# Window gather by three accumulated bf16 matmuls over 42 rows, with the per-step order of PE, ScalarE and VectorE rearranged to match

A Trainium2 kernel in raw Bass, reviewed for correctness before it was run.

## The reference

~~~python
import numpy as np
import jax
import jax.numpy as jnp
def _softmax(x, axis=-1):
    return jax.nn.softmax(x, axis=axis)
def _gelu(x):
    return jax.nn.gelu(x, approximate=True)
def _silu(x):
    return jax.nn.silu(x)
def _sigmoid(x):
    return jax.nn.sigmoid(x)
def _layernorm(x, axis=-1, eps=1e-05):
    m = jnp.mean(x, axis=axis, keepdims=True)
    v = jnp.var(x, axis=axis, keepdims=True)
    return (x - m) / jnp.sqrt(v + eps)
def _scatter_add(tgt, idx, src, axis=0):
    return tgt.at[idx].add(src)
def _segment_sum(src, seg, n):
    return jax.ops.segment_sum(src, seg, n)
kernel_name = 'mk_gnn_resnorm_d1_gnn_r32_1c1727'
def setup_inputs(seed: int=0):
    np.random.seed(seed)
    _w = jnp.asarray
    def _rec_inputs():
        import jax
        import jax.numpy as jnp
        _gk = jax.random.key(seed)
        x = -0.001812 + 1 * jax.random.normal(jax.random.fold_in(_gk, 1), (3125, 32), jnp.float32)
        _s = jax.random.randint(jax.random.fold_in(_gk, 2), (25000,), 0, 3125, jnp.int32)
        _d = jax.random.randint(jax.random.fold_in(_gk, 3), (25000,), 0, 3125, jnp.int32)
        _loop = jnp.arange(3125, dtype=jnp.int32)
        src = jnp.concatenate([_s, _d, _loop])
        dst = jnp.concatenate([_d, _s, _loop])
        _o = jnp.argsort(dst, stable=True)
        src = src[_o]
        dst = dst[_o]
        edge_attr_10 = jax.random.uniform(jax.random.fold_in(_gk, 12), (53125, 10), jnp.float32, 0.0, 0.999998)
        edge_attr_3 = 0.00158508 + 0.999651 * jax.random.normal(jax.random.fold_in(_gk, 13), (53125, 3), jnp.float32)
        edge_weight = jax.random.uniform(jax.random.fold_in(_gk, 14), (53125,), jnp.float32, 0.0, 0.999997)
        return (x, src, dst, edge_attr_10, edge_attr_3, edge_weight)
    x, src, dst, edge_attr_10, edge_attr_3, edge_weight = _rec_inputs()
    def _L0_gnn_setup():
        import jax, jax.numpy as jnp
        import numpy as np
        SQRT3 = 3.0 ** 0.5
        def _mlp(emb, w1, w2):
            h = jax.nn.relu(emb @ w1 / jnp.sqrt(jnp.float32(w1.shape[0])))
            return h @ w2 / jnp.sqrt(jnp.float32(w2.shape[0]))
        key = jax.random.key(seed)
        ks = jax.random.split(key, 10)
        N, E = (10000, 5000)
        x = jax.random.normal(ks[0], (N, 32), jnp.float32)
        edge_src = jax.random.randint(ks[1], (E,), 0, N)
        edge_dst = jax.random.randint(ks[2], (E,), 0, N)
        edge_vec = jax.random.normal(ks[3], (E, 3), jnp.float32)
        emb = jax.random.uniform(ks[4], (E, 10), jnp.float32)
        norm = jax.random.uniform(ks[5], (E,), jnp.float32)
        fc1_w1 = jax.random.normal(ks[6], (10, 16), jnp.float32)
        fc1_w2 = jax.random.normal(ks[7], (16, 512), jnp.float32)
        fc2_w1 = jax.random.normal(ks[8], (10, 16), jnp.float32)
        fc2_w2 = jax.random.normal(ks[9], (16, 384), jnp.float32)
        return dict(x=x, edge_src=edge_src, edge_dst=edge_dst, edge_vec=edge_vec, emb=emb, norm=norm, num_nodes=N, fc1_w1=fc1_w1, fc1_w2=fc1_w2, fc2_w1=fc2_w1, fc2_w2=fc2_w2)
    _L0_gnn_all = _L0_gnn_setup()
    _L0_gnn_in = {k: v for k, v in _L0_gnn_all.items() if k in ('fc1_w1', 'fc1_w2', 'fc2_w1', 'fc2_w2')}
    del _L0_gnn_all
    return {'x': x, 'src': src, 'dst': dst, 'edge_attr_10': edge_attr_10, 'edge_attr_3': edge_attr_3, 'edge_weight': edge_weight, 'L0_gnn_fc1_w1': _L0_gnn_in['fc1_w1'], 'L0_gnn_fc1_w2': _L0_gnn_in['fc1_w2'], 'L0_gnn_fc2_w1': _L0_gnn_in['fc2_w1'], 'L0_gnn_fc2_w2': _L0_gnn_in['fc2_w2']}
def reference(x, src, dst, edge_attr_10, edge_attr_3, edge_weight, L0_gnn_fc1_w1, L0_gnn_fc1_w2, L0_gnn_fc2_w1, L0_gnn_fc2_w2):
    import jax
    import jax.numpy as jnp
    def _L0_gnn_ref(x, edge_src, edge_dst, edge_vec, emb, norm, num_nodes, fc1_w1, fc1_w2, fc2_w1, fc2_w2):
        import jax, jax.numpy as jnp
        import numpy as np
        SQRT3 = 3.0 ** 0.5
        def _mlp(emb, w1, w2):
            h = jax.nn.relu(emb @ w1 / jnp.sqrt(jnp.float32(w1.shape[0])))
            return h @ w2 / jnp.sqrt(jnp.float32(w2.shape[0]))
        E = edge_vec.shape[0]
        r = edge_vec / jnp.linalg.norm(edge_vec, axis=1, keepdims=True)
        sh1 = SQRT3 * r
        xs, xd = (x[edge_src], x[edge_dst])
        s1 = jnp.concatenate([xs[:, :8], xd[:, :8]], axis=1)
        v1 = jnp.concatenate([xs[:, 8:].reshape(E, 8, 3), xd[:, 8:].reshape(E, 8, 3)], axis=1)
        w = _mlp(emb, fc1_w1, fc1_w2)
        Wss = w[:, 0:128].reshape(E, 16, 8)
        Wvv = w[:, 128:256].reshape(E, 16, 8)
        Wsv = w[:, 256:384].reshape(E, 16, 8)
        Wvs = w[:, 384:512].reshape(E, 16, 8)
        a1 = 1.0 / jnp.sqrt(32.0)
        vdot1 = jnp.einsum('euk,ek->eu', v1, sh1) / SQRT3
        s_t = a1 * (jnp.einsum('eu,euw->ew', s1, Wss) + jnp.einsum('eu,euw->ew', vdot1, Wvv))
        v_t = a1 * (jnp.einsum('eu,euw->ew', s1, Wsv)[:, :, None] * sh1[:, None, :] + jnp.einsum('euk,euw->ewk', v1, Wvs))
        w2 = _mlp(emb, fc2_w1, fc2_w2)
        Ass = w2[:, 0:64].reshape(E, 8, 8)
        Avv = w2[:, 64:128].reshape(E, 8, 8)
        Bss = w2[:, 128:192].reshape(E, 8, 8)
        Bvv = w2[:, 192:256].reshape(E, 8, 8)
        Csv = w2[:, 256:320].reshape(E, 8, 8)
        Cvs = w2[:, 320:384].reshape(E, 8, 8)
        a2 = 1.0 / jnp.sqrt(16.0)
        vdot2 = jnp.einsum('euk,ek->eu', v_t, sh1) / SQRT3
        scal = a2 * (jnp.einsum('eu,euw->ew', s_t, Ass) + jnp.einsum('eu,euw->ew', vdot2, Avv))
        gates = a2 * (jnp.einsum('eu,euw->ew', s_t, Bss) + jnp.einsum('eu,euw->ew', vdot2, Bvv))
        vecs = a2 * (jnp.einsum('eu,euw->ew', s_t, Csv)[:, :, None] * sh1[:, None, :] + jnp.einsum('euk,euw->ewk', v_t, Cvs))
        edge_out = jnp.concatenate([jnp.tanh(scal), (vecs * jnp.tanh(gates)[:, :, None]).reshape(E, 24)], axis=1)
        edge_out = edge_out * norm[:, None]
        return jax.ops.segment_sum(edge_out, edge_dst, num_segments=num_nodes)
    x = _layernorm(x + _L0_gnn_ref(x, src, dst, edge_attr_3, edge_attr_10, edge_weight, 3125, L0_gnn_fc1_w1, L0_gnn_fc1_w2, L0_gnn_fc2_w1, L0_gnn_fc2_w2), axis=-1)
    return x
_drawn_inputs = setup_inputs
def setup_inputs(seed=0):
    import zlib
    import numpy as np
    out = dict(_drawn_inputs(seed))
    spreads = {}
    factors = {}
    for name, (base, spread) in spreads.items():
        noise = np.random.default_rng([zlib.crc32(name.encode()), seed]).standard_normal(out[name].shape)
        drawn = base * np.exp(spread * noise) if base else spread * noise
        out[name] = jnp.asarray(drawn.astype(out[name].dtype))
    for name, factor in factors.items():
        out[name] = (out[name] * factor).astype(out[name].dtype)
    return out
~~~

## The kernel before

This version passed the check below.

Parts that the change does not touch are left out, as marked.

~~~python
import math
from contextlib import ExitStack
import concourse.bass as bass
from concourse import mybir
F32 = mybir.dt.float32
BF16 = mybir.dt.bfloat16
I32 = mybir.dt.int32
ALU = mybir.AluOpType
ACT = mybir.ActivationFunctionType
AX = mybir.AxisListType
N = 3125
E = 53125
D = 32
TE = 128
T = 4
BE = TE * T
NB = -(-E // BE)
EP = NB * BE
TILES = NB * T
WIN = 42
PARTS = 3
WK = PARTS * WIN
OH = 10
P = 125
NT = N // P
OC = 40
HID = 10
SB = 12
SUPERS = -(-NB // SB)
CHUNK = 32 * NT
CA = 16
TA = CA * T
HALVES = ((0, 13), (13, NT))
SQRT3 = math.sqrt(3.0)
EPS = 1e-5
def program(nc, xp, xt, src_t, dst_t, base_t, bases_row, emb, vec_t, wgt, w1, w2a, w2b, out):
    ctx = ExitStack()
    with ctx:
        def sb(name, shape, dt=F32):
            return ctx.enter_context(nc.sbuf_tensor(name, shape, dt))
        def sem(name):
            return ctx.enter_context(nc.semaphore(name))
        ident = sb("ident", [128, 128])
        ident_h = sb("ident_h", [128, 128], BF16)
        ones = sb("ones", [128, 1])
        warm = sb("warm", [128, 1])
        warmed = sb("warmed", [128, 1])
        iota_i = sb("iota_i", [128, P], I32)
        iota = sb("iota", [128, P])
        rank_i = sb("rank_i", [128, PARTS, WIN], I32)
        rank = sb("rank", [128, WK], BF16)
        strip_sum = sb("strip_sum", [128, D])
        sel_w = sb("sel_w", [128, 8])
        sel_g = sb("sel_g", [128, 4, 8])
        of_group = sb("of_group", [128, 4])
        of_part = sb("of_part", [128, 4])
        sum_m = sb("sum_m", [128, 4, 8])
        rep_m = sb("rep_m", [128, 4, 16, 8], BF16)
        less = [sb(f"less{n}", [128, 128], BF16) for n in range(2)]
        w_first = sb("w_first", [96, 2, 128], BF16)
        w_f = sb("w_f", [128, 128])
        w_z = sb("w_z", [128, 2, D])
        no_rows = sb("no_rows", [WIN, PARTS, D], BF16)
        src_i = sb("src_i", [128, TILES], I32)
        dst_i = sb("dst_i", [128, TILES], I32)
        dst_f = sb("dst_f", [128, TILES])
        base_i = sb("base_i", [128, NB], I32)
        base_f = sb("base_f", [128, NB])
        bases = sb("bases", [1, NB], I32)
        place = sb("place", [128, TILES], BF16)
        wgt_s = sb("wgt_s", [128, TILES])
        r4 = sb("r4", [128, TILES, 4])
        ext = sb("ext", [128, 1])
        misfits = sb("misfits", [1, 1], I32)
        e_dram = nc.dram_tensor("e_dram", (PARTS, NB * HID, BE), BF16, kind="Internal").ap()
        x_dram = nc.dram_tensor("x_dram", (PARTS, N + WIN, D), BF16, kind="Internal").ap()
        xs_r = [sb(f"xs{n}", [128, T, D]) for n in range(4)]
        window_r = [sb(f"window{n}", [WK, D], BF16) for n in range(3)]
        oh_r = [sb(f"oh{n}", [128, T, WK], BF16) for n in range(OH)]
        oht_r = [sb(f"oht{n}", [WK, BE], BF16) for n in range(2)]
        emb_r = [sb(f"emb{n}", [96, BE], BF16) for n in range(3)]
        e_in = sb("e_in", [SB * HID, BE])
        e_rest = sb("e_rest", [SB * HID, BE])
        e_part = sb("e_part", [SB * HID, PARTS, BE], BF16)
        fe_r = [sb(f"fe{n}", [128, T, 4, 32]) for n in range(2)]
        along = sb("along", [128, T, 3, 16])
        pair = sb("pair", [128, T, 16])
        f_r = [sb(f"f{n}", [128, BE]) for n in range(2)]
        h1_r = [sb(f"h1_{n}", [128, BE]) for n in range(2)]
        h2_r = [sb(f"h2_{n}", [128, BE]) for n in range(3)]
        p_s = sb("p_s", [128, 4, BE])
# ... lines 92 to 103 left out
        at = [20 * T * OC]
        def early(rows, size):
            first = at[0]
            at[0] += size
            assert at[0] <= NB * T * OC
            return late[0:rows, first:first + size]
        xt_s = early(P, NT * D).rearrange("p (m c) -> p m c", m=NT)
        x_rest = early(P, NT * D).rearrange("p (m c) -> p m c", m=NT)
        x_part = early(P, PARTS * NT * D // 2).bitcast(BF16).rearrange("p (n m c) -> p n m c", n=PARTS, m=NT)
        vt = early(128, 3 * TILES).rearrange("p (e k) -> p e k", k=3)
        n2_t = early(128, TILES)
        nrm_t = early(128, TILES)
        inv_t = early(128, TILES)
        tmp_t = early(128, TILES)
        place_f = early(128, TILES)
        bad = early(128, TILES)
        w1_s = early(96, 2 * 128).rearrange("p (n c) -> p n c", n=2)
        w1_mid = early(96, 128).bitcast(BF16).rearrange("p (n c) -> p n c", n=2)
        w2a_s = early(128, 2 * 128).rearrange("p (n c) -> p n c", n=2)
        xd = sb("xd", [128, T, D])
# ... lines 124 to 129 left out
        sq = sb("sq", [128, NT, D])
        st = sb("st", [128, 6, NT])
        ps = ctx.enter_context(nc.psum_tensor("ps", [128, 8, 512], F32))
        f_ps = ps[:, 4, :]
        s2_ps = ps[:, 5, :]
        h1_ps = ps[:, 5, :]
        rows_ps = ps[:, 4, 0:T * D].rearrange("p (t d) -> p t d", t=T)
        h2_ps = ps[:, 6, :]
        v_ps = ps[:, 7, :]
        node_ps = ps[:, 6, 0:WIN]
        oht_ps = ps[0:WK, 6, :].bitcast(BF16)[:, 0:BE]
        e_ps = ps[:, 7, :].rearrange("p (t g c) -> p t g c", t=T, g=4)
        src_loaded = sem("src_loaded")
        xt_loaded = sem("xt_loaded")
        vect_loaded = sem("vect_loaded")
        dst_loaded = sem("dst_loaded")
        bases_loaded = sem("bases_loaded")
# ... lines 147 to 228 left out
        STEPS = range(-5, NB + 6)
        @block.sync
        def _(sp):
            def load_window(m):
                if m >= 3:
                    sp.wait_ge(rows_done, m - 2)
                base = sp.value_load(bases[0:1, m:m + 1], min_val=0, max_val=N - 1)
                sp.dma_start(window_r[m % 3][:], x_dram[:, bass.ds(base, WIN), :]).then_inc(window_loaded[m % 3], 16)
            def load_emb(m):
                sp.wait_ge(e_stored, 16 * (m // SB + 1))
                if m >= 3:
                    sp.wait_ge(h2_done, m - 2)
                for first in (0, 32, 64):
                    sp.dma_start(emb_r[m % 3][first:first + PARTS * HID], e_dram[:, m * HID:m * HID + HID, :]
                                 ).then_inc(emb_loaded[m % 3], 16)
            def load_super(q):
                rows = min(SB, NB - SB * q) * HID
                if q >= 1:
                    sp.wait_ge(e_part_ready, PARTS * q)
                sp.dma_start(e_in[0:rows], emb[SB * HID * q:SB * HID * q + rows, :]).then_inc(e_loaded, 16)
            def store_super(q):
                rows = min(SB, NB - SB * q) * HID
                sp.wait_ge(e_part_ready, PARTS * (q + 1))
                sp.dma_start(e_dram[:, SB * HID * q:SB * HID * q + rows, :].rearrange("n r e -> r n e"), e_part[0:rows]
                             ).then_inc(e_stored, 16)
            sp.dma_start(src_i[:, 0:TA], src_t[:, 0:TA]).then_inc(src_loaded, 16)
            sp.dma_start(xt_s, xp.rearrange("(p m) c -> p m c", p=P)).then_inc(xt_loaded, 16)
            load_super(0)
            sp.dma_start(bases[:], bases_row).then_inc(bases_loaded, 16)
            sp.dma_start(w1_s, w1).then_inc(weights_loaded, 16)
            sp.dma_start(w2a_s, w2a).then_inc(weights_loaded, 16)
            sp.dma_start(w_z[:].rearrange("p n c -> p (n c)"), w2b).then_inc(weights_loaded, 16)
            sp.wait_ge(zeroed, 1)
            sp.dma_start(x_dram[:, N:N + WIN, :].rearrange("n m c -> m n c"), no_rows[:]).then_inc(x_stored, 16)
            for n in range(PARTS):
                sp.wait_ge(x_part_ready, n + 1)
                sp.dma_start(x_dram[n, 0:N, :].rearrange("(p m) c -> p m c", p=P), x_part[:, n, :, :]).then_inc(x_stored, 16)
            sp.wait_ge(bases_loaded, 16)
            sp.wait_ge(x_stored, 64)
            load_window(0)
            load_window(1)
            sp.wait_ge(emb_zeroed, 3)
            load_emb(0)
            load_window(2)
            load_emb(1)
# ... lines 274 to 294 left out
        def _(pool):
# ... lines 296 to 316 left out
            def rest_of_emb(q, n):
                rows = min(SB, NB - SB * q) * HID
                pool.wait_ge(e_part_ready, PARTS * q + n + 1)
                if n == 0:
                    nc.gpsimd.tensor_tensor(e_rest[0:rows], e_in[0:rows], e_part[0:rows, 0, :], ALU.subtract
# ... lines 322 to 330 left out
            def directions(m):
# ... lines 332 to 338 left out
                if m == CA:
                    pool.wait_ge(r4_ready, 2)
                nc.gpsimd.tensor_tensor(along[:], fe[:, :, 1:4, 0:16], r, ALU.mult).then_inc(fe_step, 1)
                nc.gpsimd.tensor_tensor(fe[:, :, 1:4, 16:32], fe[:, :, 0:1, 0:16].to_broadcast([128, T, 3, 16]), r,
                                        ALU.mult).then_inc(directed, 1)
                pool.wait_ge(fe_step, 2 * m + 1)
                nc.gpsimd.tensor_tensor(pair[:], along[:, :, 0, :], along[:, :, 1, :], ALU.add).then_inc(fe_step, 1)
                pool.wait_ge(fe_step, 2 * m + 2)
                nc.gpsimd.tensor_tensor(fe[:, :, 0, 16:32], pair[:], along[:, :, 2, :], ALU.add).then_inc(along_done, 1)
            nc.gpsimd.memset(no_rows[:], 0.0).then_inc(zeroed, 1)
            nc.gpsimd.memset(ones[:], 1.0).then_inc(pool_consts, 1)
            nc.gpsimd.memset(ident[:], 0.0).then_inc(pool_consts, 1)
            nc.gpsimd.iota(iota_i[:], pattern=[[1, P]], base=0, channel_multiplier=0).then_inc(pool_consts, 1)
            nc.gpsimd.iota(rank_i[:], pattern=[[0, PARTS], [1, WIN]], base=0, channel_multiplier=0).then_inc(pool_consts, 1)
            pool.wait_ge(pool_consts, 4)
            nc.gpsimd.affine_select(out=ident[:], in_=ident[:], compare_op=ALU.not_equal, fill=1.0, base=0,
                                    pattern=[[-1, 128]], channel_multiplier=1).then_inc(pool_consts, 1)
            for n in range(3):
                nc.gpsimd.memset(emb_r[n][:], 0.0).then_inc(emb_zeroed, 1)
            pool.wait_ge(src_loaded, 16)
            gather(0, 0, T)
# ... lines 360 to 400 left out
        def _(act):
            def tanhs(k):
                act.wait_ge(gsc_done, k + 1)
                nc.scalar.activation(eo_all[:, k, :, 0:16], gsc[:], ACT.Tanh).then_inc(tanh_done, 1)
            def copy_oht(m):
                act.wait_ge(oht_turned, m + 1)
                if m >= 2:
                    act.wait_ge(rows_done, m - 1)
                nc.scalar.copy(oht_r[m % 2][:], oht_ps).then_inc(oht_copied, 1)
            def copy_f(m):
                act.wait_ge(f_turned, m + 1)
                if m >= 2:
                    act.wait_ge(g_done, m - 1)
                nc.scalar.copy(f_r[m % 2][:], f_ps).then_inc(f_copied, 1)
            def copy_u(k):
                act.wait_ge(s2_done, k + 1)
                if k >= 2:
                    act.wait_ge(tr_done, k - 1)
                nc.scalar.copy(u_r[k % 2][:], s2_ps).then_inc(u_ready, 1)
            def copy_sources(m):
                act.wait_ge(gathered[m % 4], 16 * T * (m // 4 + 1))
                if m >= 2:
# ... lines 423 to 425 left out
            def copy_rows(m):
                act.wait_ge(rows_done, m + 1)
                if m >= 2:
                    act.wait_ge(f_turned, m - 1)
                nc.scalar.copy(fe_r[m % 2][:, :, :, 8:16], rows_ps.rearrange("p t (g u) -> p t g u", u=8)
                               ).then_inc(rows_copied, 1)
            def copy_one_hot(k):
                act.wait_ge(oh_made, k + 1)
                if k >= 2:
                    act.wait_ge(node_done, k - 1)
                nc.scalar.copy(ohs_r[k % 2][:], oh_r[k % OH][:, :, 0:WIN]).then_inc(ohs_ready, 1)
            def part_of_v(m, n):
                act.wait_ge(s1_step, 3 * m + n + 1)
                nc.scalar.copy(v_s[:], v_ps).then_inc(v_step, 1)
            def hidden_1(m):
                act.wait_ge(h1_done, m + 1)
                if m >= 2:
                    act.wait_ge(p_done, m - 1)
                nc.scalar.activation(h1_r[m % 2][:], h1_ps, ACT.Relu, scale=1.0 / math.sqrt(10.0)).then_inc(h1_ready, 1)
            def hidden_2(m):
                act.wait_ge(h2_done, m + 1)
                if m >= 3:
                    act.wait_ge(z_done, m - 2)
                nc.scalar.activation(h2_r[m % 3][:], h2_ps, ACT.Relu, scale=1.0 / math.sqrt(10.0)).then_inc(h2_ready, 1)
            def part_of_emb(q, n):
# ... lines 451 to 455 left out
                else:
                    act.wait_ge(e_rest_ready, q + 1)
                nc.scalar.copy(e_part[0:rows, n, :], (e_in if n == 0 else e_rest)[0:rows]).then_inc(e_part_ready, 1)
            def later_emb(i):
                if i >= 3 and i % SB == 3 and i // SB + 1 < SUPERS:
# ... lines 461 to 469 left out
            nc.scalar.activation(nrm_t[:, 0:TA], n2_t[:, 0:TA], ACT.Sqrt).then_inc(norm_ready, 1)
            for n in range(PARTS):
                if n == 0:
                    act.wait_ge(xt_loaded, 16)
                else:
                    act.wait_ge(x_rest_ready, n)
                nc.scalar.copy(x_part[:, n, :, :], xt_s if n == 0 else x_rest).then_inc(x_part_ready, 1)
                if n == 0:
                    part_of_emb(0, 0)
            part_of_emb(0, 1)
            act.wait_ge(e_part_ready, PARTS)
            act.dma_start(e_dram[:, 0:SB * HID, :].rearrange("n r e -> r n e"), e_part[0:SB * HID]).then_inc(e_stored, 16)
            for i in STEPS:
                if real(i + 4):
                    copy_oht(i + 4)
                if real(i - 4):
                    copy_one_hot(i - 4)
                if real(i + 3) and i >= 2:
                    copy_sources(i + 3)
                if real(i - 4):
                    tanhs(i - 4)
                if real(i):
                    part_of_v(i, 0)
                if real(i + 1):
                    hidden_1(i + 1)
                if real(i):
                    part_of_v(i, 1)
                if real(i + 1):
                    hidden_2(i + 1)
                if real(i + 3) and i < 2:
                    copy_sources(i + 3)
                if real(i + 3):
                    copy_rows(i + 3)
                if real(i):
                    part_of_v(i, 2)
                if real(i - 1):
                    copy_u(i - 1)
                if real(i + 2):
                    copy_f(i + 2)
                later_emb(i)
                if i == 2:
                    act.wait_ge(n2_ready, 2)
                    nc.scalar.activation(nrm_t[:, TA:TILES], n2_t[:, TA:TILES], ACT.Sqrt).then_inc(norm_ready, 1)
            nc.scalar.activation(warmed[:], warm[:], ACT.Sqrt)
            for n, (first, end) in enumerate(HALVES):
                act.wait_ge(nodes_turned, n + 1)
# ... lines 516 to 522 left out
        def _(dve):
            setup = [0]
            def link(ins):
                setup[0] += 1
                ins.then_inc(setup_step, 1)
                dve.wait_ge(setup_step, setup[0])
            def one_hot(m):
                nc.vector.tensor_tensor(oh_r[m % OH][:], rank[:].unsqueeze(1).to_broadcast([128, T, WK]),
                                        place[:, T * m:T * m + T].unsqueeze(2).to_broadcast([128, T, WK]),
                                        ALU.is_equal).then_inc(oh_made, 1)
            def rest_of_x(n):
                dve.wait_ge(x_part_ready, n + 1)
                nc.vector.tensor_tensor(x_rest, xt_s if n == 0 else x_rest, x_part[:, n, :, :], ALU.subtract).then_inc(x_rest_ready, 1)
            def directions(step, first, end):
                part = slice(first, end)
                if step == 0:
                    dve.wait_ge(vect_loaded, 16 if first == 0 else 32)
                    return nc.vector.tensor_tensor(r4[:, part, 1:4], vt[:, part], vt[:, part], ALU.mult)
                if step == 1:
                    return nc.vector.tensor_reduce(n2_t[:, part], r4[:, part, 1:4], AX.X, ALU.add)
                if step == 2:
                    dve.wait_ge(norm_ready, 1 if first == 0 else 2)
                    return nc.vector.reciprocal(inv_t[:, part], nrm_t[:, part])
                if step == 3:
# ... lines 547 to 553 left out
                return nc.vector.tensor_tensor(r4[:, part, 1:4], vt[:, part],
                                               inv_t[:, part].unsqueeze(2).to_broadcast([128, end - first, 3]), ALU.mult)
            nc.vector.memset(warm[:], 1.0).then_inc(warm_set, 1)
            nc.vector.memset(r4[:, :, 0:1], 1.0).then_inc(setup_step, 1)
            setup[0] += 1
            dve.wait_ge(pool_consts, 5)
            link(nc.vector.tensor_copy(ident_h[:], ident[:]))
            link(nc.vector.tensor_copy(rank[:], rank_i[:].rearrange("p n m -> p (n m)")))
            nc.vector.memset(acc[:], 0.0).then_inc(acc_zeroed, 1)
            link(directions(0, 0, TA))
            directions(1, 0, TA).then_inc(n2_ready, 1)
            for step in range(2, 7):
                link(directions(step, 0, TA))
            directions(7, 0, TA).then_inc(r4_ready, 1)
            rest_of_x(0)
            dve.wait_ge(dst_loaded, 32)
            link(nc.vector.tensor_copy(dst_f[:], dst_i[:]))
            link(nc.vector.tensor_copy(base_f[:], base_i[:]))
            dve.wait_ge(x_rest_ready, 1)
            rest_of_x(1)
            link(nc.vector.tensor_tensor(place_f.rearrange("p (b t) -> p b t", t=T), dst_f[:].rearrange("p (b t) -> p b t", t=T),
                                         base_f[:].unsqueeze(2).to_broadcast([128, NB, T]), ALU.subtract))
            nc.vector.tensor_copy(place[:], place_f).then_inc(place_ready, 1)
            dve.wait_ge(place_ready, 1)
            one_hot(0)
# ... lines 579 to 582 left out
            dve.wait_ge(misfit_sum, 1)
            nc.vector.tensor_copy(misfits[:], ps[0:1, 7, 0:1]).then_inc(misfits_ready, 1)
            nc.vector.tensor_copy(iota[:], iota_i[:]).then_inc(consts_ready, 1)
            link(nc.vector.tensor_reduce(strip_sum[:], ident[:].rearrange("p (g c) -> p c g", g=4), AX.X, ALU.add))
            nc.vector.tensor_scalar(centre[:], strip_sum[:], -1.0 / D, None, ALU.add).then_inc(consts_ready, 1)
            link(nc.vector.tensor_reduce(sel_w[:], ident[:].rearrange("p (j c) -> p c j", j=16), AX.X, ALU.add))
            link(nc.vector.memset(sum_m[:, 3:4, :], 0.0))
            nc.vector.tensor_copy(sum_m[:, 0:3, :], sel_w[:].unsqueeze(1).to_broadcast([128, 3, 8])).then_inc(consts_ready, 1)
            c1, c2 = 0.25 / math.sqrt(32.0), 1.0 / 16.0
            dve.wait_ge(weights_loaded, 48)
# ... lines 593 to 595 left out
            nc.vector.tensor_copy(w_first[32:64], w1_mid[32:64]).then_inc(weights_ready, 1)
            nc.vector.tensor_tensor(w_first[64:96], w1_s[64:96], w1_mid[64:96], ALU.subtract).then_inc(weights_ready, 1)
            link(nc.vector.tensor_scalar(w_f[:], w2a_s[:, 1, :], c1 * SQRT3, None, ALU.mult))
            nc.vector.scalar_tensor_tensor(out=w_f[:], in0=w2a_s[:, 0, :], scalar=c1, in1=w_f[:], op0=ALU.mult,
# ... lines 600 to 609 left out
            for g in range(4):
                link(nc.vector.tensor_scalar(sel_g[:, g, :], sel_w[:], of_group[:, g:g + 1], of_part[:, 0:1], ALU.mult, ALU.mult))
                nc.vector.tensor_copy(rep_m[:, g], sel_g[:, g, :].unsqueeze(1).to_broadcast([128, 16, 8])).then_inc(rep_step, 1)
            def products(m):
                dve.wait_ge(g_done, m + 1)
                dve.wait_ge(h1_ready, m + 1)
                nc.vector.tensor_tensor(p_s[:], ps[:, 0:4, :], h1_r[m % 2][:].unsqueeze(1).to_broadcast([128, 4, BE]),
                                        ALU.mult).then_inc(p_done, 1)
            def base_of(k):
                if k == 0:
                    dve.wait_ge(bases_loaded, 16)
                return dve.value_load(bases[0:1, k:k + 1], min_val=0, max_val=N - 1)
            def accumulate(k, base):
                dve.wait_ge(node_done, k + 1)
                if k == 0:
                    dve.wait_ge(acc_zeroed, 1)
                nodes = acc[:, bass.ds(base, WIN)]
                nc.vector.tensor_tensor(nodes, nodes, node_ps, ALU.add).then_inc(acc_done, 1)
            def gated(k):
                gates = eo_all[:, k, :, 0:16]
# ... lines 630 to 661 left out
                nc.vector.tensor_tensor(gsc[:], m2[:, :, 0, :], m2[:, :, 1, :], ALU.add).then_inc(gsc_done, 1)
            for i in STEPS:
                if i == NB + 4:
                    flag = dve.value_load(misfits[0:1, 0:1], min_val=0, max_val=EP)
                if real(i):
                    products(i)
                if real(i - 5):
                    accumulate(i - 5, base_of(i - 5))
                if real(i - 3):
                    gates(i - 3)
                if real(i - 1):
                    products2(i - 1)
                if real(i - 4):
                    gated(i - 4)
                if real(i - 3):
                    gate_sums(i - 3)
                if real(i - 4):
                    outputs(i - 4)
                if real(i + 5) and i + 5 >= 2:
                    one_hot(i + 5)
                for step, at_step in enumerate((0, 1, 3, 4, 5, 6, 7, 8)):
                    if i == at_step:
                        if step >= 1 and step != 2:
                            dve.wait_ge(r4_step, step if step < 2 else step - 1)
                        ins = directions(step, TA, TILES)
                        if step == 1:
# ... lines 688 to 692 left out
            with dve.If(flag):
                dve.wait_ge(acc_done, NB)
                nc.vector.memset(acc[:], 0.0).then_inc(fb_step, 1)
                dve.wait_ge(fb_step, 1)
                with dve.Fori(0, NB) as i:
                    nc.vector.tensor_copy(dst_w[:], dst_f[:, bass.ds(i * T, T)]).then_inc(fb_step, 1)
                    nc.vector.tensor_copy(eo_s, eo_all[:, bass.ds(i, 1), :, 8:OC].rearrange("p b t d -> p (b t) d")
                                          ).then_inc(fb_step, 1)
                    dve.wait_ge(fb_step, i * (2 + 2 * NT) + 3)
                    dve.sem_inc(fb_turn, 1)
                    with dve.Fori(0, NT) as m:
                        nc.vector.tensor_tensor(oh_w, iota[:].unsqueeze(1).to_broadcast([128, T, P]),
                                                dst_w[:].unsqueeze(2).to_broadcast([128, T, P]), ALU.is_equal).then_inc(fb_oh, 1)
                        dve.wait_ge(fb_oh, i * NT + m + 1)
                        nc.vector.tensor_scalar(dst_w[:], dst_w[:], -float(P), None, ALU.add).then_inc(fb_step, 1)
                        dve.wait_ge(fb_mm, i * NT + m + 1)
                        nodes = acc[0:D, bass.ds(m * P, P)]
                        nc.vector.tensor_tensor(nodes, nodes, ps[0:D, 0, 0:P], ALU.add).then_inc(fb_step, 1)
                        dve.wait_ge(fb_step, i * (2 + 2 * NT) + m * 2 + 5)
                nc.vector.engine_nop().then_inc(sums_ready, 1)
            with dve.Else():
                dve.wait_ge(acc_done, NB)
                nc.vector.engine_nop().then_inc(sums_ready, 1)
            turned = [0]
# ... lines 717 to 745 left out
        def _(pe):
            def turn_one_hot(m):
                pe.wait_ge(oh_made, m + 1)
                if m >= 1:
                    pe.wait_ge(oht_copied, m)
                if m >= 4:
                    pe.wait_ge(h2_ready, m - 3)
                if m >= 9:
                    pe.wait_ge(acc_done, m - 8)
                for t in range(T):
                    last = nc.tensor.transpose(oht_ps[:, TE * t:TE * t + TE], oh_r[m % OH][:, t, :], ident_h[:])
                last.then_inc(oht_turned, 1)
            def turn_features(m):
                pe.wait_ge(along_done, m + 1)
                pe.wait_ge(rows_copied, min(m + 2, NB))
                for t in range(T):
                    last = nc.tensor.transpose(f_ps[:, TE * t:TE * t + TE],
                                               fe_r[m % 2][:, t].rearrange("p g c -> p (g c)"), ident[:])
                last.then_inc(f_turned, 1)
            def sum_1(m):
                pe.wait_ge(p_done, m + 1)
                if m == 0:
# ... lines 768 to 770 left out
                for g in range(4):
                    last = nc.tensor.matmul(v_ps[32 * g:32 * g + 32], sum_m[:].rearrange("p n c -> p (n c)"), p_s[:, g, :],
                                            start=True, stop=True)
                last.then_inc(s1_step, 1)
            def less_part(m, n):
                pe.wait_ge(v_step, 3 * m + n + 1)
                nc.tensor.matmul(v_ps, less[n][:], v_s[:], start=False, stop=True, skip_group_check=True).then_inc(s1_step, 1)
            def sum_2(k):
                pe.wait_ge(z_done, k + 1)
                pe.wait_ge(h1_ready, min(k + 3, NB))
                for g in range(4):
                    last = nc.tensor.matmul(s2_ps[32 * g:32 * g + 32], w_z[:, min(g, 1), :], z_s[:, g, :],
                                            start=True, stop=True)
                last.then_inc(s2_done, 1)
            def over_nodes(k):
                pe.wait_ge(eo_done, k + 1)
                pe.wait_ge(h2_ready, min(k + 6, NB))
                for t in range(T):
                    last = nc.tensor.matmul(node_ps[32 * t:32 * t + 32], eo_all[:, k, t, 8:OC], ohs_r[k % 2][:, t, :],
                                            start=True, stop=True)
                last.then_inc(node_done, 1)
            def repeat(k):
                pe.wait_ge(p_done, min(k + 2, NB))
                pe.wait_ge(v_step, 3 * k + 3)
                for g in range(4):
                    last = nc.tensor.matmul(ps[:, g, :], rep_m[32 * g:32 * g + 32, g].rearrange("p j c -> p (j c)"), v_s[32 * g:32 * g + 32],
                                            start=True, stop=True)
                last.then_inc(rep_done, 1)
            def rows(m):
                pe.wait_ge(window_loaded[m % 3], 16 * (m // 3 + 1))
                pe.wait_ge(oht_copied, m + 1)
                if m == 1:
                    pe.wait_ge(rows_copied, 1)
                if m >= 2:
                    pe.wait_ge(f_copied, m - 1)
                for t in range(T):
                    last = nc.tensor.matmul(rows_ps[:, t, :], oht_r[m % 2][:, TE * t:TE * t + TE], window_r[m % 3][:],
                                            start=True, stop=True)
                last.then_inc(rows_done, 1)
            def turn(k):
                pe.wait_ge(u_ready, k + 1)
                pe.wait_ge(v_step, 3 * min(k + 3, NB))
                if k >= 1:
                    pe.wait_ge(e_free, k)
                for t in range(T):
                    last = nc.tensor.transpose(ps[:, 7, TE * t:TE * t + TE], u_r[k % 2][:, TE * t:TE * t + TE], ident[:])
                last.then_inc(tr_done, 1)
            def hidden(m):
                pe.wait_ge(emb_loaded[m % 3], 48 * (m // 3 + 1))
                pe.wait_ge(oht_copied, min(m + 4, NB))
                if m >= 3:
                    pe.wait_ge(u_ready, m - 2)
                nc.tensor.matmul(h1_ps, w_first[:, 0, :], emb_r[m % 3][:], start=True, stop=True).then_inc(h1_done, 1)
                nc.tensor.matmul(h2_ps, w_first[:, 1, :], emb_r[m % 3][:], start=True, stop=True).then_inc(h2_done, 1)
            def first_layer(m):
                pe.wait_ge(f_copied, m + 1)
                if m >= 2:
                    pe.wait_ge(z_done, m - 1)
                for g in range(4):
                    last = nc.tensor.matmul(ps[:, g, :], w_f[32 * g:32 * g + 32], f_r[m % 2][32 * g:32 * g + 32],
                                            start=True, stop=True)
                last.then_inc(g_done, 1)
            def misfits_of_all():
                pe.wait_ge(pool_consts, 5)
                pe.wait_ge(misfit_parts, 1)
                nc.tensor.matmul(ps[0:1, 7, 0:1], ext[:], ones[:], start=True, stop=True).then_inc(misfit_sum, 1)
            def keep_warm(n):
                for _ in range(n):
                    nc.tensor.matmul(ps[:, 0, 0:128], ident[:], ident[:], start=True, stop=True)
            def nodes_themselves():
                pe.wait_ge(nodes_loaded, 16)
                for h in range(2):
                    for g in range(4):
                        nc.tensor.matmul(ps[32 * g:32 * g + 32, 2 + h, 0:CHUNK // 2], centre[32 * g:32 * g + 32],
                                         xt_n[32 * g:32 * g + 32, h * CHUNK // 2:(h + 1) * CHUNK // 2], start=True, stop=False)
            for i in STEPS:
                if real(i - 1):
                    repeat(i - 1)
                if real(i + 4):
                    turn_one_hot(i + 4)
                if i == -4:
                    misfits_of_all()
                    keep_warm(8)
                if real(i):
                    sum_1(i)
                if real(i + 3):
                    rows(i + 3)
                if i == -3:
                    keep_warm(8)
                if i == -1:
                    pe.wait_ge(weights_ready, 4)
                    pe.wait_ge(misfits_ready, 1)
                    pe.wait_ge(consts_ready, 3)
                if real(i + 1):
                    hidden(i + 1)
                if real(i):
                    less_part(i, 0)
                if real(i + 1):
                    first_layer(i + 1)
                if real(i):
                    less_part(i, 1)
                if real(i - 4):
                    over_nodes(i - 4)
                if real(i - 1):
                    sum_2(i - 1)
                if real(i - 2):
                    turn(i - 2)
                if real(i + 2):
                    turn_features(i + 2)
                if i == NB:
                    flag = pe.value_load(misfits[0:1, 0:1], min_val=0, max_val=EP)
                    nodes_themselves()
                    keep_warm(4)
                if i == NB + 1:
                    keep_warm(8)
                if i in (NB + 2, NB + 3):
                    keep_warm(4)
            with pe.If(flag):
                with pe.Fori(0, NB) as i:
                    with pe.Fori(0, NT) as m:
                        pe.wait_ge(fb_oh, i * NT + m + 1)
                        for t in range(T):
                            last = nc.tensor.matmul(ps[0:D, 0, 0:P], eo_s[:, t, :], oh_w[:, t, :],
                                                    start=(t == 0), stop=(t == T - 1))
                        last.then_inc(fb_mm, 1)
            with pe.Else():
                pe.nop()
            pe.wait_ge(sums_ready, 1)
            for h in range(2):
                for g in range(4):
                    first = g * CHUNK + h * CHUNK // 2
                    last = nc.tensor.matmul(ps[32 * g:32 * g + 32, 2 + h, 0:CHUNK // 2], centre[:],
                                            acc[:, first:first + CHUNK // 2], start=False, stop=True)
            last.then_inc(nodes_summed, 1)
def kernel(x, src, dst, edge_attr_10, edge_attr_3, edge_weight,
           L0_gnn_fc1_w1, L0_gnn_fc1_w2, L0_gnn_fc2_w1, L0_gnn_fc2_w2):
# ... lines 907 to 925 left out
    w1[:, 0:PARTS * HID, 0] = np.tile(np.repeat(w11, 8, axis=1), (PARTS, 1))
    w1[:, 0:PARTS * HID, 1] = np.tile(np.repeat(w21, 8, axis=1), (PARTS, 1))
# ... lines 928 to 943 left out
    for name, a in given.items():
        a = np.ascontiguousarray(a)
        arrays[f"in_{name}"] = a
        args[name] = nc.dram_tensor(f"in_{name}", a.shape, mybir.dt.from_np(a.dtype), kind="ExternalInput").ap()
    args["out"] = nc.dram_tensor("out_y", (N, D), F32, kind="ExternalOutput").ap()
# ... lines 949 to 952 left out
~~~

## The change

The three bf16 parts of x now sit side by side in each row of `x_dram`, so a window is 42 rows of 96 values. The one-hot and its transpose shrink from 126 columns to 42. `rows` rebuilds fp32 values by accumulating three matmuls per tile in PSUM. The step is also reordered: `over_nodes` moves one trip later, the hidden layer is split in two, tanh moves one trip earlier and `accumulate` goes behind `gated`, so that waits on the critical chain are met sooner.

~~~diff
--- before.py
+++ after.py
@@ -18,9 +18,8 @@
 EP = NB * BE
 TILES = NB * T
 WIN = 42
 PARTS = 3
-WK = PARTS * WIN
 OH = 10
 P = 125
 NT = N // P
 OC = 40
@@ -46,10 +45,10 @@
         warm = sb("warm", [128, 1])
         warmed = sb("warmed", [128, 1])
         iota_i = sb("iota_i", [128, P], I32)
         iota = sb("iota", [128, P])
-        rank_i = sb("rank_i", [128, PARTS, WIN], I32)
-        rank = sb("rank", [128, WK], BF16)
+        rank_i = sb("rank_i", [128, WIN], I32)
+        rank = sb("rank", [128, WIN], BF16)
         strip_sum = sb("strip_sum", [128, D])
         sel_w = sb("sel_w", [128, 8])
         sel_g = sb("sel_g", [128, 4, 8])
         of_group = sb("of_group", [128, 4])
@@ -59,9 +58,9 @@
         less = [sb(f"less{n}", [128, 128], BF16) for n in range(2)]
         w_first = sb("w_first", [96, 2, 128], BF16)
         w_f = sb("w_f", [128, 128])
         w_z = sb("w_z", [128, 2, D])
-        no_rows = sb("no_rows", [WIN, PARTS, D], BF16)
+        no_rows = sb("no_rows", [WIN, PARTS * D], BF16)
         src_i = sb("src_i", [128, TILES], I32)
         dst_i = sb("dst_i", [128, TILES], I32)
         dst_f = sb("dst_f", [128, TILES])
         base_i = sb("base_i", [128, NB], I32)
@@ -72,13 +71,13 @@
         r4 = sb("r4", [128, TILES, 4])
         ext = sb("ext", [128, 1])
         misfits = sb("misfits", [1, 1], I32)
         e_dram = nc.dram_tensor("e_dram", (PARTS, NB * HID, BE), BF16, kind="Internal").ap()
-        x_dram = nc.dram_tensor("x_dram", (PARTS, N + WIN, D), BF16, kind="Internal").ap()
+        x_dram = nc.dram_tensor("x_dram", (N + WIN, PARTS * D), BF16, kind="Internal").ap()
         xs_r = [sb(f"xs{n}", [128, T, D]) for n in range(4)]
-        window_r = [sb(f"window{n}", [WK, D], BF16) for n in range(3)]
-        oh_r = [sb(f"oh{n}", [128, T, WK], BF16) for n in range(OH)]
-        oht_r = [sb(f"oht{n}", [WK, BE], BF16) for n in range(2)]
+        window_r = [sb(f"window{n}", [WIN, PARTS, D], BF16) for n in range(3)]
+        oh_r = [sb(f"oh{n}", [128, T, WIN], BF16) for n in range(OH)]
+        oht_r = [sb(f"oht{n}", [WIN, BE], BF16) for n in range(2)]
         emb_r = [sb(f"emb{n}", [96, BE], BF16) for n in range(3)]
         e_in = sb("e_in", [SB * HID, BE])
         e_rest = sb("e_rest", [SB * HID, BE])
         e_part = sb("e_part", [SB * HID, PARTS, BE], BF16)
@@ -108,9 +107,9 @@
             assert at[0] <= NB * T * OC
             return late[0:rows, first:first + size]
         xt_s = early(P, NT * D).rearrange("p (m c) -> p m c", m=NT)
         x_rest = early(P, NT * D).rearrange("p (m c) -> p m c", m=NT)
-        x_part = early(P, PARTS * NT * D // 2).bitcast(BF16).rearrange("p (n m c) -> p n m c", n=PARTS, m=NT)
+        x_part = early(P, PARTS * NT * D // 2).bitcast(BF16).rearrange("p (m n c) -> p m n c", n=PARTS, m=NT)
         vt = early(128, 3 * TILES).rearrange("p (e k) -> p e k", k=3)
         n2_t = early(128, TILES)
         nrm_t = early(128, TILES)
         inv_t = early(128, TILES)
@@ -136,9 +135,9 @@
         rows_ps = ps[:, 4, 0:T * D].rearrange("p (t d) -> p t d", t=T)
         h2_ps = ps[:, 6, :]
         v_ps = ps[:, 7, :]
         node_ps = ps[:, 6, 0:WIN]
-        oht_ps = ps[0:WK, 6, :].bitcast(BF16)[:, 0:BE]
+        oht_ps = ps[0:WIN, 6, :].bitcast(BF16)[:, 0:BE]
         e_ps = ps[:, 7, :].rearrange("p (t g c) -> p t g c", t=T, g=4)
         src_loaded = sem("src_loaded")
         xt_loaded = sem("xt_loaded")
         vect_loaded = sem("vect_loaded")
@@ -232,9 +231,10 @@
             def load_window(m):
                 if m >= 3:
                     sp.wait_ge(rows_done, m - 2)
                 base = sp.value_load(bases[0:1, m:m + 1], min_val=0, max_val=N - 1)
-                sp.dma_start(window_r[m % 3][:], x_dram[:, bass.ds(base, WIN), :]).then_inc(window_loaded[m % 3], 16)
+                sp.dma_start(window_r[m % 3][:], x_dram[bass.ds(base, WIN), :].rearrange("m (n c) -> m n c", n=PARTS)
+                             ).then_inc(window_loaded[m % 3], 16)
             def load_emb(m):
                 sp.wait_ge(e_stored, 16 * (m // SB + 1))
                 if m >= 3:
                     sp.wait_ge(h2_done, m - 2)
@@ -258,14 +258,14 @@
             sp.dma_start(w1_s, w1).then_inc(weights_loaded, 16)
             sp.dma_start(w2a_s, w2a).then_inc(weights_loaded, 16)
             sp.dma_start(w_z[:].rearrange("p n c -> p (n c)"), w2b).then_inc(weights_loaded, 16)
             sp.wait_ge(zeroed, 1)
-            sp.dma_start(x_dram[:, N:N + WIN, :].rearrange("n m c -> m n c"), no_rows[:]).then_inc(x_stored, 16)
-            for n in range(PARTS):
-                sp.wait_ge(x_part_ready, n + 1)
-                sp.dma_start(x_dram[n, 0:N, :].rearrange("(p m) c -> p m c", p=P), x_part[:, n, :, :]).then_inc(x_stored, 16)
+            sp.dma_start(x_dram[N:N + WIN, :], no_rows[:]).then_inc(x_stored, 16)
+            sp.wait_ge(x_part_ready, PARTS)
+            sp.dma_start(x_dram[0:N, :].rearrange("(p m) c -> p m c", p=P), x_part.rearrange("p m n c -> p m (n c)")
+                         ).then_inc(x_stored, 16)
             sp.wait_ge(bases_loaded, 16)
-            sp.wait_ge(x_stored, 64)
+            sp.wait_ge(x_stored, 32)
             load_window(0)
             load_window(1)
             sp.wait_ge(emb_zeroed, 3)
             load_emb(0)
@@ -348,9 +348,9 @@
             nc.gpsimd.memset(no_rows[:], 0.0).then_inc(zeroed, 1)
             nc.gpsimd.memset(ones[:], 1.0).then_inc(pool_consts, 1)
             nc.gpsimd.memset(ident[:], 0.0).then_inc(pool_consts, 1)
             nc.gpsimd.iota(iota_i[:], pattern=[[1, P]], base=0, channel_multiplier=0).then_inc(pool_consts, 1)
-            nc.gpsimd.iota(rank_i[:], pattern=[[0, PARTS], [1, WIN]], base=0, channel_multiplier=0).then_inc(pool_consts, 1)
+            nc.gpsimd.iota(rank_i[:], pattern=[[1, WIN]], base=0, channel_multiplier=0).then_inc(pool_consts, 1)
             pool.wait_ge(pool_consts, 4)
             nc.gpsimd.affine_select(out=ident[:], in_=ident[:], compare_op=ALU.not_equal, fill=1.0, base=0,
                                     pattern=[[-1, 128]], channel_multiplier=1).then_inc(pool_consts, 1)
             for n in range(3):
@@ -432,9 +432,9 @@
             def copy_one_hot(k):
                 act.wait_ge(oh_made, k + 1)
                 if k >= 2:
                     act.wait_ge(node_done, k - 1)
-                nc.scalar.copy(ohs_r[k % 2][:], oh_r[k % OH][:, :, 0:WIN]).then_inc(ohs_ready, 1)
+                nc.scalar.copy(ohs_r[k % 2][:], oh_r[k % OH][:]).then_inc(ohs_ready, 1)
             def part_of_v(m, n):
                 act.wait_ge(s1_step, 3 * m + n + 1)
                 nc.scalar.copy(v_s[:], v_ps).then_inc(v_step, 1)
             def hidden_1(m):
@@ -472,41 +472,41 @@
                 if n == 0:
                     act.wait_ge(xt_loaded, 16)
                 else:
                     act.wait_ge(x_rest_ready, n)
-                nc.scalar.copy(x_part[:, n, :, :], xt_s if n == 0 else x_rest).then_inc(x_part_ready, 1)
+                nc.scalar.copy(x_part[:, :, n, :], xt_s if n == 0 else x_rest).then_inc(x_part_ready, 1)
                 if n == 0:
                     part_of_emb(0, 0)
             part_of_emb(0, 1)
             act.wait_ge(e_part_ready, PARTS)
             act.dma_start(e_dram[:, 0:SB * HID, :].rearrange("n r e -> r n e"), e_part[0:SB * HID]).then_inc(e_stored, 16)
             for i in STEPS:
-                if real(i + 4):
-                    copy_oht(i + 4)
-                if real(i - 4):
-                    copy_one_hot(i - 4)
-                if real(i + 3) and i >= 2:
-                    copy_sources(i + 3)
-                if real(i - 4):
-                    tanhs(i - 4)
                 if real(i):
                     part_of_v(i, 0)
                 if real(i + 1):
                     hidden_1(i + 1)
                 if real(i):
                     part_of_v(i, 1)
-                if real(i + 1):
-                    hidden_2(i + 1)
                 if real(i + 3) and i < 2:
                     copy_sources(i + 3)
                 if real(i + 3):
                     copy_rows(i + 3)
+                if real(i + 3) and i >= 2:
+                    copy_sources(i + 3)
+                if real(i + 4):
+                    copy_oht(i + 4)
                 if real(i):
                     part_of_v(i, 2)
+                if real(i - 3):
+                    tanhs(i - 3)
                 if real(i - 1):
                     copy_u(i - 1)
                 if real(i + 2):
                     copy_f(i + 2)
+                if real(i - 4):
+                    copy_one_hot(i - 4)
+                if real(i + 1):
+                    hidden_2(i + 1)
                 later_emb(i)
                 if i == 2:
                     act.wait_ge(n2_ready, 2)
                     nc.scalar.activation(nrm_t[:, TA:TILES], n2_t[:, TA:TILES], ACT.Sqrt).then_inc(norm_ready, 1)
@@ -526,14 +526,14 @@
                 setup[0] += 1
                 ins.then_inc(setup_step, 1)
                 dve.wait_ge(setup_step, setup[0])
             def one_hot(m):
-                nc.vector.tensor_tensor(oh_r[m % OH][:], rank[:].unsqueeze(1).to_broadcast([128, T, WK]),
-                                        place[:, T * m:T * m + T].unsqueeze(2).to_broadcast([128, T, WK]),
+                nc.vector.tensor_tensor(oh_r[m % OH][:], rank[:].unsqueeze(1).to_broadcast([128, T, WIN]),
+                                        place[:, T * m:T * m + T].unsqueeze(2).to_broadcast([128, T, WIN]),
                                         ALU.is_equal).then_inc(oh_made, 1)
             def rest_of_x(n):
                 dve.wait_ge(x_part_ready, n + 1)
-                nc.vector.tensor_tensor(x_rest, xt_s if n == 0 else x_rest, x_part[:, n, :, :], ALU.subtract).then_inc(x_rest_ready, 1)
+                nc.vector.tensor_tensor(x_rest, xt_s if n == 0 else x_rest, x_part[:, :, n, :], ALU.subtract).then_inc(x_rest_ready, 1)
             def directions(step, first, end):
                 part = slice(first, end)
                 if step == 0:
                     dve.wait_ge(vect_loaded, 16 if first == 0 else 32)
@@ -557,9 +557,9 @@
             nc.vector.memset(r4[:, :, 0:1], 1.0).then_inc(setup_step, 1)
             setup[0] += 1
             dve.wait_ge(pool_consts, 5)
             link(nc.vector.tensor_copy(ident_h[:], ident[:]))
-            link(nc.vector.tensor_copy(rank[:], rank_i[:].rearrange("p n m -> p (n m)")))
+            link(nc.vector.tensor_copy(rank[:], rank_i[:]))
             nc.vector.memset(acc[:], 0.0).then_inc(acc_zeroed, 1)
             link(directions(0, 0, TA))
             directions(1, 0, TA).then_inc(n2_ready, 1)
             for step in range(2, 7):
@@ -664,16 +664,18 @@
                 if i == NB + 4:
                     flag = dve.value_load(misfits[0:1, 0:1], min_val=0, max_val=EP)
                 if real(i):
                     products(i)
-                if real(i - 5):
-                    accumulate(i - 5, base_of(i - 5))
                 if real(i - 3):
                     gates(i - 3)
                 if real(i - 1):
                     products2(i - 1)
+                if real(i - 5):
+                    base = base_of(i - 5)
                 if real(i - 4):
                     gated(i - 4)
+                if real(i - 5):
+                    accumulate(i - 5, base)
                 if real(i - 3):
                     gate_sums(i - 3)
                 if real(i - 4):
                     outputs(i - 4)
@@ -783,8 +785,10 @@
                                             start=True, stop=True)
                 last.then_inc(s2_done, 1)
             def over_nodes(k):
                 pe.wait_ge(eo_done, k + 1)
+                if k + 6 > NB:
+                    pe.wait_ge(ohs_ready, k + 1)
                 pe.wait_ge(h2_ready, min(k + 6, NB))
                 for t in range(T):
                     last = nc.tensor.matmul(node_ps[32 * t:32 * t + 32], eo_all[:, k, t, 8:OC], ohs_r[k % 2][:, t, :],
                                             start=True, stop=True)
@@ -803,10 +807,11 @@
                     pe.wait_ge(rows_copied, 1)
                 if m >= 2:
                     pe.wait_ge(f_copied, m - 1)
                 for t in range(T):
-                    last = nc.tensor.matmul(rows_ps[:, t, :], oht_r[m % 2][:, TE * t:TE * t + TE], window_r[m % 3][:],
-                                            start=True, stop=True)
+                    for n in range(PARTS):
+                        last = nc.tensor.matmul(rows_ps[:, t, :], oht_r[m % 2][:, TE * t:TE * t + TE],
+                                                window_r[m % 3][:, n, :], start=(n == 0), stop=(n == PARTS - 1))
                 last.then_inc(rows_done, 1)
             def turn(k):
                 pe.wait_ge(u_ready, k + 1)
                 pe.wait_ge(v_step, 3 * min(k + 3, NB))
@@ -814,14 +819,17 @@
                     pe.wait_ge(e_free, k)
                 for t in range(T):
                     last = nc.tensor.transpose(ps[:, 7, TE * t:TE * t + TE], u_r[k % 2][:, TE * t:TE * t + TE], ident[:])
                 last.then_inc(tr_done, 1)
-            def hidden(m):
+            def hidden_1(m):
                 pe.wait_ge(emb_loaded[m % 3], 48 * (m // 3 + 1))
-                pe.wait_ge(oht_copied, min(m + 4, NB))
                 if m >= 3:
                     pe.wait_ge(u_ready, m - 2)
                 nc.tensor.matmul(h1_ps, w_first[:, 0, :], emb_r[m % 3][:], start=True, stop=True).then_inc(h1_done, 1)
+            def hidden_2(m):
+                pe.wait_ge(oht_copied, min(m + 4, NB))
+                if m + 3 >= NB:
+                    pe.wait_ge(acc_done, m - 5)
                 nc.tensor.matmul(h2_ps, w_first[:, 1, :], emb_r[m % 3][:], start=True, stop=True).then_inc(h2_done, 1)
             def first_layer(m):
                 pe.wait_ge(f_copied, m + 1)
                 if m >= 2:
@@ -845,46 +853,48 @@
                                          xt_n[32 * g:32 * g + 32, h * CHUNK // 2:(h + 1) * CHUNK // 2], start=True, stop=False)
             for i in STEPS:
                 if real(i - 1):
                     repeat(i - 1)
-                if real(i + 4):
-                    turn_one_hot(i + 4)
+                if real(i):
+                    sum_1(i)
+                if real(i - 5):
+                    over_nodes(i - 5)
+                if real(i + 3):
+                    rows(i + 3)
                 if i == -4:
                     misfits_of_all()
                     keep_warm(8)
-                if real(i):
-                    sum_1(i)
-                if real(i + 3):
-                    rows(i + 3)
                 if i == -3:
                     keep_warm(8)
                 if i == -1:
                     pe.wait_ge(weights_ready, 4)
                     pe.wait_ge(misfits_ready, 1)
                     pe.wait_ge(consts_ready, 3)
                 if real(i + 1):
-                    hidden(i + 1)
+                    hidden_1(i + 1)
                 if real(i):
                     less_part(i, 0)
                 if real(i + 1):
                     first_layer(i + 1)
+                if real(i + 4):
+                    turn_one_hot(i + 4)
                 if real(i):
                     less_part(i, 1)
-                if real(i - 4):
-                    over_nodes(i - 4)
                 if real(i - 1):
                     sum_2(i - 1)
                 if real(i - 2):
                     turn(i - 2)
                 if real(i + 2):
                     turn_features(i + 2)
+                if real(i + 1):
+                    hidden_2(i + 1)
                 if i == NB:
                     flag = pe.value_load(misfits[0:1, 0:1], min_val=0, max_val=EP)
                     nodes_themselves()
                     keep_warm(4)
-                if i == NB + 1:
+                if i in (NB + 1, NB + 2):
                     keep_warm(8)
-                if i in (NB + 2, NB + 3):
+                if i == NB + 3:
                     keep_warm(4)
             with pe.If(flag):
                 with pe.Fori(0, NB) as i:
                     with pe.Fori(0, NT) as m:
~~~

## The check

The check is the build for the chip, then a run in the instruction-level simulator with its race detector on. The run must end, and the outputs must be finite and agree with the reference within bounds. The ways it can end:

A. it passes
B. a data race: two accesses to the same memory (SBUF, PSUM or DRAM) that nothing orders, a PSUM bank conflict among them
C. a semaphore race: a wait that different increments can meet, or an increment or clear that is not ordered with a wait and can change what the wait sees
D. deadlock or hang: instructions wait on each other for ever, whether the build finds the cycle, the simulator stops, or the run times out
E. NaN or inf turns up in an output or on the way
F. wrong values: finite, but they differ from the reference by more than the check allows
G. a read of memory that was never written or still holds another tile's data, or an access out of bounds
H. the build refuses the kernel: no space, an operand or instruction that the hardware rules do not allow, or a check of the builder such as low-precision accumulation
I. the chip stops the program with an error

## The review, before the run

NB is 104. The order within each step was traced per engine, for the first trips, the steady state and the tail.

**Bank 6** (`node_ps`, `oht_ps`, `h2_ps`) changes most. The PE order in step i is `over_nodes(i-5)`, `turn_one_hot(i+4)`, `hidden_2(i+1)`.
- `over_nodes` waits `h2_ready >= k+6`, which is i+1, so ScalarE has read h2 of block i.
- `turn_one_hot` waits `acc_done >= m-8`, which is i-4, so `accumulate(i-5)` is finished.
- `hidden_2` waits `oht_copied >= m+4`, which is i+5. Where no turn remains (`m + 3 >= NB`) it waits `acc_done >= m-5`, again i-4.
- From step 104 on neither of the last two exists. `over_nodes(k)` then relies on `eo_done >= k+1`: `outputs(k)` follows `accumulate(k-1)` in the same VectorE step. Safe.

**Bank 5.** PE `hidden_1` lost its `oht_copied` wait.
- For m=1 and 2, `sum_1(m-1)` precedes it and needs `products(m-1)`, which waits `h1_ready >= m`.
- From m=3, `u_ready >= m-2` covers both h1 and s2.
- In the tail, `sum_2(103)` must follow `copy_u(102)`. `over_nodes(99)` in that step waits `ohs_ready >= 100`, and `copy_one_hot(99)` comes after `copy_u(102)` in ScalarE step 103. Safe.

**Banks 0-3, 4 and 7.** `rows`/`turn_features`, `repeat`/`first_layer` and `sum_1`/`turn` keep their relative order and waits. `sum_1` must wait for `e_free` in hidden lines. If `gates` increments it, there is no cycle. If `gate_sums` did, sum_1 → gate_sums → accumulate → over_nodes → sum_1 would close. The names and the early place of `gates` speak for the former.

**`ohs_r`.** For k+6 <= 104, `h2_ready >= k+6` comes from `hidden_2(k+5)`, issued right after `copy_one_hot(k)` in ScalarE step k+4. The tail has the new explicit wait. Reuse waits `node_done >= k-1`.

**`oh_r`, ten slots, no wait in `one_hot`.** `one_hot(i+5)` overwrites block i-5. Its last reader, `copy_one_hot(i-5)`, is in ScalarE step i-1. `accumulate(i-5)` runs earlier in VectorE step i and waits on `over_nodes(i-5)`, hence on `hidden_2(i)` behind that copy. Safe.

**gsc and tanh.** `tanhs(i-3)` waits for `gate_sums(i-3)` of the same step. The next `gate_sums` follows `gated`, which needs that tanh. No cycle: PE items 3, 8, 9 and 13 each wait only on earlier work.

**DRAM and x parts.** Two stores give 32, matching `sp.wait_ge(x_stored, 32)`. The parts store waits `x_part_ready` 3. Window rows reach at most N-1+42, inside N+WIN. `x_part` "p m n c" merges (n c) contiguously. The ScalarE/VectorE exchange on it is already serial.

**Rows accumulation.** The Trainium skill's PSUM page says a starting matmul clears written bits over the whole bank, not data. Each tile's three matmuls finish before the next starts, so no open sum is lost. The [42,128] by [42,32] operands match the [128,32] output. Three bf16 parts in fp32 lose nothing against the old sum.

**Other shapes.** The iota, `rank`, `oht_ps` and transposes agree at 42. `pool_consts` still reaches 5. bf16 transpose pairs are aligned.

**Least trust.** For i >= 2, `copy_sources(i+3)` now follows `copy_rows(i+3)`; before, it always preceded it. Pool `directions(m)` reads `fe[:, :, :, 0:16]`, both halves. If its hidden waits name only `rows_copied`, columns 0:8 race, and the reuse of `xs_r` could too. The hidden end of `copy_sources` has room for its own increment, so separate waits by the gather and `directions` are likely. Likewise, a leftover `WK` in a hidden line would stop the build, but every visible use was replaced.

Chances: A 0.69, B 0.14, C 0.01, D 0.07, E 0.01, F 0.02, G 0.02, H 0.03, I 0.01.

Forecast: A

## The result

The version passed the check. It also gave the right result on a Trainium2 chip.

## An earlier try

An earlier version of this change failed with a data race:

~~~text
RaceCondition: Single-core race (core 0)
WRITE(ohs1) without proper synchronization with prior op READ(ohs1) which is PE instruction #4978, but this WRITE is only synchronized with PE instructions through #4969.
Prior Instruction I-23685 :  PE Matmult wait:S[h2_ready]>=104 out=[dt.float32@ps_set+3072:[[4096, 32], [1, 42]]] in=[dt.float32@ohs1_set:[[168, 128], [1, 42]], dt.float32@eo_all_set+15848:[[16640, 128], [1, 32]]] start_tensor_calc=True stop_tensor_calc=True tile_size=(128, 32) tile_position=(0, 0) 
Current Instruction I-12041 : ACT TensorCopy wait:S[node_done]>=98 out=[dt.float32@ohs1_set:[[168, 128], [1, 168]]] in=[dt.bfloat16@oh9_set:[[168, 128], [1, 168]]]  update:S[ohs_ready]++1
~~~

From that version to this one:

~~~diff
--- before.py
+++ after.py
@@ -780,18 +780,20 @@
             def sum_2(k):
                 pe.wait_ge(z_done, k + 1)
                 pe.wait_ge(h1_ready, min(k + 3, NB))
                 for g in range(4):
                     last = nc.tensor.matmul(s2_ps[32 * g:32 * g + 32], w_z[:, min(g, 1), :], z_s[:, g, :],
                                             start=True, stop=True)
                 last.then_inc(s2_done, 1)
             def over_nodes(k):
                 pe.wait_ge(eo_done, k + 1)
+                if k + 6 > NB:
+                    pe.wait_ge(ohs_ready, k + 1)
                 pe.wait_ge(h2_ready, min(k + 6, NB))
                 for t in range(T):
                     last = nc.tensor.matmul(node_ps[32 * t:32 * t + 32], eo_all[:, k, t, 8:OC], ohs_r[k % 2][:, t, :],
                                             start=True, stop=True)
                 last.then_inc(node_done, 1)
             def repeat(k):
                 pe.wait_ge(p_done, min(k + 2, NB))
                 pe.wait_ge(v_step, 3 * k + 3)
                 for g in range(4):
~~~

## Why

The earlier try decides the riskiest place, the tail of `over_nodes`. The code diff between the two versions is two lines: `if k + 6 > NB:` and `pe.wait_ge(ohs_ready, k + 1)`. Without them the detector stopped on `ohs1`; with them the version passes.

**What the report names.** The ScalarE write waits `S[node_done]>=98`. In `copy_one_hot(k)` that wait is `k - 1`, so k is 99, which fits `oh9` (99 mod 10) and `ohs1` (99 mod 2). The PE read has offset 15848 in `eo_all`. That is 99 · 160 + 8, so it is `over_nodes(99)`, tile 0. The read of block 99 ran ahead of the write that should feed it.

**Why only the tail.** In ScalarE step k+4, `copy_one_hot(k)` stands before `hidden_2(k+5)`. Up to k = 98, `h2_ready >= k+6` therefore implies that the copy is done. From k = 99 on, `min(k + 6, NB)` stays at 104. `hidden_2(103)` reaches that count in ScalarE step 102, while `copy_one_hot(99)` is in step 103. The capped wait no longer says anything about the copy.

`eo_done` does not help either. `tanhs` now runs at `i - 3`, one step ahead of `copy_one_hot(i - 4)`. Before the change, `copy_one_hot(i - 4)` stood ahead of `tanhs(i - 4)`, so output k came after copy k, if the left-out lines of `gated` and `outputs` wait as their names suggest.

**The new wait closes no cycle.** `copy_one_hot(99)` needs `node_done >= 98`, from `over_nodes(97)` in PE step 102. `copy_u(102)`, ahead of it in ScalarE step 103, needs `sum_2(102)` in PE step 103. `over_nodes(99)` is in PE step 104, later than both.

**Bank 5 in the tail.** `hidden_1` stops at m = 103, in PE step 102, and its `u_ready` wait stops with it. In step 103 `over_nodes(98)` still orders `sum_2(102)` behind `copy_u(101)` through `h2_ready >= 104`. In step 104, among the lines printed, only the new `ohs_ready` wait puts `sum_2(103)` behind `copy_u(102)`. Whether a left-out wait of `products2` also does so is not settled, since the earlier report names only `ohs1`.

**Bank 6.** In PE step i, `over_nodes(i-5)` waits `h2_ready` i+1, `turn_one_hot(i+4)` waits `acc_done` i-4, and `hidden_2(i+1)` waits `oht_copied` i+5. After the last turn that last wait stays capped at 104 and orders nothing new, so `if m + 3 >= NB:` adds `acc_done >= m-5`. Dropping it would let h2 overwrite `node_ps` before `accumulate` has read it (not run).

**Rows.** The loop has `t` outside and `n` inside, so each tile's sum closes before the next one starts. By the Trainium skill's PSUM page, a starting matmul clears the written bits of the whole bank in the quadrants it writes. On the chip, with the loops swapped, tiles 0 to 2 would lose their first and largest part and give wrong values (not run).

**Counts.** Two stores raise `x_stored` to 32, and the wait asks for 32. A wait left at 64 would never be met (not run).

**Not settled.** The order of `copy_sources` against `directions`, the reuse of `xs_r`, and the place of `e_free` rest on lines left out. The pass shows they hold in the simulated run, not which line holds them.

## On a chip

A simulator pass leaves open how the accesses fall under real timing; by the Trainium skill's PSUM page, two engines meeting in one bank and quadrant raise an error there and mostly give wrong data. This version also gave the right result on a Trainium2 chip. That result alone would not prove that every access is ordered, so the order rests on the code's waits and on the detector's pass.

## The review in hindsight

The review was right, and the deciding step was its `ohs_r` paragraph. It traced `h2_ready >= k+6` back to `hidden_2(k+5)`, saw that this sits behind `copy_one_hot(k)`, and found the bound k+6 <= 104 with "The tail has the new explicit wait." That is exactly the place where the earlier try raced. It also saw that the same wait orders `sum_2(103)` behind `copy_u(102)` in bank 5.

One real flaw is the deadlock argument: "PE items 3, 8, 9 and 13 each wait only on earlier work" gives positions without naming the calls or their waits, so a reader cannot check it. The new `ohs_ready` wait was likewise not placed against `node_done` and `s2_done` to show that it closes no cycle, although the printed lines allow that.

The least trust went to `copy_sources` and left-out waits, which was fair for what could be read. The tail of `over_nodes`, where a wait changes its meaning by the cap, was treated as closed, and correctly so.

## What to carry to other kernels

When the order of calls on an engine changes, list which semaphore implied which buffer before the change and check each implication again. A wait capped with `min(k + c, NB)` stops implying later work once the cap is reached, so work out the last trips with numbers. In a quadrant of a PSUM bank shared by several accumulating outputs, finish each sum before the next starting matmul there.
